# A change to a kernel

A Trainium2 kernel in raw Bass. Each change is traced through the code before it is run; then its result is given, and at the end why.

## The inputs

From the reference program:

~~~python
kernel_name = 'mk_adaln_d2_jaxref_r8_ebb0d4'
~~~

The reference program's inputs, by name, type and shape:

~~~text
L0_attn_x: float32 [4, 1024, 128]
L0_attn_context: float32 [2, 256, 128]
L0_attn_Wqkvu: float32 [512, 128]
L0_attn_bqkvu: float32 [512]
L0_attn_Wout: float32 [128, 128]
L0_attn_bout: float32 [128]
L0_attn_theta: float32 [16, 1, 8]
L0_attn_ln_w: float32 [128]
L0_attn_ln_b: float32 [128]
L0_ffn_Wg: float32 [128, 8]
L0_ffn_bg: float32 [8]
L0_ffn_W1: float32 [8, 128, 512]
L0_ffn_W2: float32 [8, 128, 512]
L0_ffn_W3: float32 [8, 512, 128]
L0_c: float32 [4, 128]
L0_wmod: float32 [128, 768]
L1_attn_Wq: float32 [128, 1024]
L1_attn_bq: float32 [1024]
L1_attn_Wk: float32 [128, 1024]
L1_attn_bk: float32 [1024]
L1_attn_Wv: float32 [128, 1024]
L1_attn_bv: float32 [1024]
L1_attn_Wo: float32 [1024, 128]
L1_attn_bo: float32 [128]
L1_ffn_router_w: float32 [128, 16]
L1_ffn_wg_r: float32 [16, 128, 32]
L1_ffn_wu_r: float32 [16, 128, 32]
L1_ffn_wd_r: float32 [16, 32, 128]
L1_ffn_wg_s: float32 [2, 128, 64]
L1_ffn_wu_s: float32 [2, 128, 64]
L1_ffn_wd_s: float32 [2, 64, 128]
L1_c: float32 [4, 128]
L1_wmod: float32 [128, 768]
~~~

## The kernel

This version passes the check below. Parts that the changes do not touch are left out, as marked.

~~~python
from contextlib import ExitStack
import numpy as np
import concourse.bass as bass
from concourse import mybir
from concourse.alu_op_type import AluOpType as ALU
ACT = mybir.ActivationFunctionType
F32 = mybir.dt.float32
F32R = mybir.dt.float32r
I32 = mybir.dt.int32
AX = mybir.AxisListType
P = 128
B, T, D = 4, 1024, 128
TB = T // P
NT = B * TB
G4 = 4
NGRP = NT // G4
# ... lines 17 to 20 left out
NSLOT = E0 * CAP
# ... lines 22 to 25 left out
NH, DH = 16, 64
HD = NH * DH
PH = NH // 4
E1, MR = 16, 32
NS, MS = 2, 64
MB = E1 * MR // P
# ... lines 32 to 38 left out
def rows(ap, count):
    p, w = ap.shape
    return ap.unsqueeze(1).to_broadcast([p, count, w])
class Steps:
    def __init__(self, sem):
        self.sem, self.n = sem, 0
    def did(self, ins):
        ins.then_inc(self.sem, 1)
        self.n += 1
        return self.n
# ... lines 49 to 55 left out
class Kernel:
    def __init__(self, nc, ctx, io):
        self.nc, self.ctx, self.io = nc, ctx, io
        self.mem, self.outer = ctx, []
        self.S = Semaphores(nc, ctx)
        self.pe, self.act, self.dve, self.pool, self.sp = nc.tensor, nc.scalar, nc.vector, nc.gpsimd, nc.sync
        self.psum = ctx.enter_context(nc.psum_tensor("psum", [P, 8, 512], F32))
        self.bank = [self.psum[:, i, :] for i in range(8)]
        self.vs = Steps(self.S["vector_step"])
        self.phases = 0
    def sb(self, name, shape, dt=F32):
        return self.mem.enter_context(self.nc.sbuf_tensor(f"sb_{name}", shape, dt))
# ... lines 68 to 79 left out
    def buffers(self):
        nc, io, sb = self.nc, self.io, self.sb
# ... lines 82 to 84 left out
        self.rowsb = sb("rows", [P, io["rows"].shape[1]])
# ... lines 86 to 91 left out
        self.h3T = sb("m_h3t", [P, NT * P])
# ... lines 93 to 95 left out
        for table, tile in ((CONSTS, self.consts), (COLS, self.cols), (ROWS, self.rowsb)):
            at = 0
# ... lines 98 to 101 left out
        self.chosen = nc.dram_tensor("chosen", [2 * NT * P, D], F32).ap()
    def stat_buffers(self, tag, n):
        sb = self.sb
# ... lines 105 to 107 left out
        sb = self.sb
# ... lines 109 to 111 left out
        self.LG = sb("lg", [P, NT, E0])
# ... lines 113 to 131 left out
        self.xn = sb("xn", [P, G4, D])
# ... lines 133 to 148 left out
    def l0_sync(self):
        sp, S, io = self.sp, self.S, self.io
# ... lines 151 to 166 left out
        part = NSLOT // 4
# ... lines 168 to 175 left out
        g, S = self.pool, self.S
# ... lines 177 to 191 left out
    def mod_tensor(self, lay):
        pe, S, bank, w = self.pe, self.S, self.bank, self.wmod[lay]
# ... lines 194 to 205 left out
        for b in range(B):
            first, second = bank[1 + 2 * (b % 2)], bank[(2, 0)[b % 2]]
# ... lines 208 to 214 left out
    def rotation_tensor(self):
        pe, S = self.pe, self.S
        pe.wait_ge(S["dma_consts"], 16)
        for k in range(2):
            pe.wait_ge(S["tok"], k + 1)
            for half in range(2):
                bk = self.bank[5 + half]
# ... lines 222 to 227 left out
        pe, S, bank = self.pe, self.S, self.bank
# ... lines 229 to 234 left out
        pe, S, bank = self.pe, self.S, self.bank
        pe.wait_ge(S["l0_hT"], g + 1)
        for j, bk in ((0, bank[3]), (1, bank[0])):
# ... lines 238 to 249 left out
        pe, S, bank = self.pe, self.S, self.bank
# ... lines 251 to 258 left out
        pe, S, bank = self.pe, self.S, self.bank
# ... lines 260 to 268 left out
        pe, S, bank = self.pe, self.S, self.bank
# ... lines 270 to 275 left out
        pe, S, bank = self.pe, self.S, self.bank
# ... lines 277 to 283 left out
        pe, S, bank = self.pe, self.S, self.bank
# ... lines 285 to 290 left out
        pe, S, bank = self.pe, self.S, self.bank
# ... lines 292 to 296 left out
    def route_tensor(self, b, g):
        pe, S, bank = self.pe, self.S, self.bank
# ... lines 299 to 301 left out
        at, w = 2 * D, TB * E0
# ... lines 303 to 306 left out
        pe, S = self.pe, self.S
# ... lines 308 to 340 left out
    def mod_scalar(self, lay):
        act, S, bank, mT, mB = self.act, self.S, self.bank, self.mT[lay], self.mB[lay]
        act.wait_ge(S["mod_T"], lay + 1)
        act.copy(mT[:], bank[0][:, 0:6 * B].rearrange("p (j b) -> p j b", j=6)).then_inc(S["mod_evT"], 1)
        for b in range(B):
            first, second = bank[1 + 2 * (b % 2)], bank[(2, 0)[b % 2]]
# ... lines 347 to 350 left out
        act, S = self.act, self.S
# ... lines 352 to 360 left out
        act, S = self.act, self.S
# ... lines 362 to 370 left out
        act, S, b = self.act, self.S, g // 2
# ... lines 372 to 376 left out
        act, S = self.act, self.S
# ... lines 378 to 381 left out
        act, S = self.act, self.S
# ... lines 383 to 388 left out
        act, S = self.act, self.S
# ... lines 390 to 397 left out
        act, S = self.act, self.S
# ... lines 399 to 403 left out
        act, S = self.act, self.S
# ... lines 405 to 413 left out
        act, S = self.act, self.S
# ... lines 415 to 418 left out
    def l0_scalar(self):
        act, S, io = self.act, self.S, self.io
# ... lines 421 to 452 left out
        v, vs = self.dve, self.vs
# ... lines 454 to 466 left out
    def stats(self, tiles, buf, at):
        v, vs = self.dve, self.vs
        st, mv, y, _, _, nm = buf
# ... lines 470 to 477 left out
    def mod_vector_first(self, lay):
        v, S = self.dve, self.S
        v.wait_ge(S["sc"], 1)
        v.wait_ge(S["mod_B"], lay * B)
        v.tensor_copy(self.scB[:], self.sc[:, lay, :].unsqueeze(2).to_broadcast([P, B, P])).then_inc(S["mod_scB"], 1)
    def mod_vector(self, lay):
        v, S, vs, mT, mB = self.dve, self.S, self.vs, self.mT[lay], self.mB[lay]
# ... lines 485 to 501 left out
        v, S, vs, th, cnt, r = self.dve, self.S, self.vs, self.th, self.cnt, self.tokT[1]
# ... lines 503 to 511 left out
        for part, src in ((C1, th), (C2, r), (C3, r)):
# ... lines 513 to 524 left out
    def l0_stats(self, b):
        v, S = self.dve, self.S
        v.wait_ge(S[f"dma_x{b}"], 16)
        at = slice(b * TB, (b + 1) * TB)
        self.stats([self.X[:, n, :] for n in range(b * TB, (b + 1) * TB)], self.stA, at).then_inc(S["ln1"], 1)
    def keys_biased(self, g):
        v, S = self.dve, self.S
        for j, bk in ((0, self.bank[3]), (1, self.bank[0])):
# ... lines 533 to 535 left out
            v.tensor_tensor(self.kv[:, 2 * j:2 * j + 2, :], bk.rearrange("p (a b) -> p a b", a=2),
                            rows(self.c["bkv"], 2), ALU.add).then_inc(S["l0_kvadd"], 1)
    def keys_rotated(self, g):
        v, S, half = self.dve, self.S, g % 2
# ... lines 540 to 545 left out
        v, S, b = self.dve, self.S, g // 2
        v.wait_ge(S["l0_state"], g + 1)
        both = self.bank[5][:, 0:2 * D].rearrange("p (k d) -> p k d", k=2)
# ... lines 549 to 554 left out
    def state_closed(self, b):
        v, S = self.dve, self.S
        v.wait_ge(S["l0_kva"], 2 * b + 2)
        v.wait_ge(S["l0_omm"], 2 * b)
        v.tensor_tensor(self.KVm[:], self.KVa[:], rows(self.c["headmask"], 2), ALU.mult).then_inc(S["l0_kvm"], 1)
    def out_weights(self, b):
        v, S, g = self.dve, self.S, self.gate[0, 2][:, b, :]
# ... lines 562 to 569 left out
        v, S, half = self.dve, self.S, g % 2
# ... lines 571 to 579 left out
        v, S = self.dve, self.S
# ... lines 581 to 585 left out
        v, S = self.dve, self.S
# ... lines 587 to 589 left out
    def output_added(self, g):
        v, S, bank = self.dve, self.S, self.bank
# ... lines 592 to 595 left out
        v.tensor_tensor(xs, xs, rows(self.gbo[:], G4), ALU.add).then_inc(S["l0_x"], 1)
    def input_stats(self, g):
        v, S = self.dve, self.S
        v.wait_ge(S["l0_x"], g + 1)
        v.wait_ge(S["l0_hn"], g)
        self.stats([self.X[:, g * G4 + i, :] for i in range(G4)], self.stC, slice(0, G4)).then_inc(S["ln3"], 1)
    def input_modulated(self, g):
        v, S, vs, b = self.dve, self.S, self.vs, g // 2
# ... lines 604 to 606 left out
        v.tensor_tensor(self.hm[:], self.hm[:], rows(self.mB[0][:, b, 3, :], G4), ALU.add).then_inc(S["l0_h2"], 1)
    def input_gated(self, g):
        v, S, bank = self.dve, self.S, self.bank
        v.wait_ge(S["l0_lgmm"], g + 1)
        v.tensor_tensor(self.LG[:, g * G4:(g + 1) * G4, :], bank[4][:, 0:G4 * E0].rearrange("p (a b) -> p a b", a=G4),
                        rows(self.c["bg"], G4), ALU.add).then_inc(S["l0_lg"], 1)
    def top2(self, buf, lg, oh, n, e, iota, top, first=None):
        v, vs = self.dve, self.vs
# ... lines 615 to 637 left out
        v, S = self.dve, self.S
# ... lines 639 to 644 left out
    def route_slots(self, b):
        v, S, vs = self.dve, self.S, self.vs
        bt = slice(b * TB, (b + 1) * TB)
        oh, seq, wk, pre, sf, sv, cum = self.oh, self.seq, self.rwk, self.pre, self.sf, self.sv, self.cum
        at, w = 2 * D, TB * E0
# ... lines 650 to 691 left out
        v, S, vs = self.dve, self.S, self.vs
# ... lines 693 to 744 left out
        sb = self.sb
# ... lines 746 to 756 left out
    def experts_sync(self):
        sp, S, io = self.sp, self.S, self.io
        def load_weights(e):
            i = e % 2
            sp.dma_start(self.w12[:, i, 0, :], io["w1"][e]).then_inc(S[f"dma_e_w{i}"], 16)
            sp.dma_start(self.w12[:, i, 1, :], io["w2"][e]).then_inc(S[f"dma_e_w{i}"], 16)
# ... lines 763 to 773 left out
        sp.dma_start(self.raw_kv[:], io["wkv1"]).then_inc(S["dma_wkv1"], 16)
        sp.dma_start(self.raw_gu[:], io["wgu"]).then_inc(S["dma_wgu"], 16)
        sp.dma_start(self.raw_q[:].rearrange("p h d -> p (h d)"), io["wq1"]).then_inc(S["dma_wq1"], 16)
        self.load_wo(0)
        self.load_wo(1)
        sp.dma_start(self.csQ[:].rearrange("p k t -> p (k t)"), io["csq"].to_broadcast([P, 2 * T])
# ... lines 780 to 786 stand in the diff
        for e in range(E0):
# ... lines 788 to 796 left out
    def experts_gpsimd(self):
        g, S = self.pool, self.S
        g.wait_ge(S["dma_zeroed"], 2 * B * 16)
        for e in range(E0):
            g.wait_ge(S["e_row"], e + 1)
            g.wait_ge(S["e_y"], e + 1)
            for a in range(ST):
                g.indirect_dma_start(out=self.chosen, out_offset=bass.IndirectOffsetOnAxis(
                    ap=self.row[:, e % 2, a:a + 1], axis=0), in_=self.ey[:, e % 2, a, :], in_offset=None,
                    bounds_check=2 * NT * P - 1, oob_is_err=False).then_inc(S[f"dma_e_y{e % 2}"], 16)
    def slots_tensor(self, e):
        pe, S, bank, i = self.pe, self.S, self.bank, e % 2
        pe.wait_ge(S[f"dma_e_x{i}"], 16 * (e // 2 + 1))
        pe.wait_ge(S["e_xT"], e)
        for a in range(ST):
            bk, col = (6, a) if a < 4 else (7, 0)
            ins = pe.transpose(bank[bk][:, col * P:(col + 1) * P], self.xe[:, i, a, 0:D], self.c["ident"])
        ins.then_inc(S["e_tr"], 1)
    def experts_tensor(self):
        pe, S, bank = self.pe, self.S, self.bank
        three = ((0, 0), (0, 1), (1, 0))
        self.slots_tensor(0)
        for e in range(E0):
# ... lines 820 to 837 left out
            for a in range(ST):
                bk, col = (4, a) if a < 4 else (5, 0)
# ... lines 840 to 843 left out
    def weights_scalar(self, e, m):
        act, S, i = self.act, self.S, e % 2
# ... lines 846 to 849 left out
        act.copy(self.ews[:, i, 0, :, cols], self.w12[:, i, :, cols]).then_inc(S["e_wh"], 1)
    def weights_vector(self, e, m):
        v, S, i = self.dve, self.S, e % 2
# ... lines 853 to 856 left out
    def experts_scalar(self):
        act, S, bank = self.act, self.S, self.bank
# ... lines 859 to 863 left out
        for e in range(E0):
            for m in range(NB):
# ... lines 866 to 873 left out
                if e and m % 2 == 0:
                    for name, hi, raw, _ in split[:1]:
                        act.wait_ge(S[f"dma_{name}"], 16)
                        act.copy(hi, raw).then_inc(S["w_high"], 1)
# ... lines 878 to 895 left out
        v, S, vs, i = self.dve, self.S, self.vs, e % 2
        both = self.psum[:, 6:8, :].rearrange("p k x -> p (k x)")[:, 0:CAP]
# ... lines 898 to 911 left out
        v, S, vs, bank = self.dve, self.S, self.vs, self.bank
# ... lines 913 to 942 left out
    def l1_weights(self):
        sb = self.sb
        self.Wkv = [sb(f"wkv{k}", [P, 2, HD], F32R) for k in range(2)]
# ... lines 946 to 952 stand in the diff
    def l1_buffers(self):
        sb = self.sb
# ... lines 955 to 963 stand in the diff
        self.Kb = twice("kb", [P, 2 * PH, DH])
# ... lines 965 to 973 stand in the diff
        self.xn1 = sb("a_xn", [P, G4, D])
        self.st1, self.st3 = (self.stat_buffers(f"s{x}", G4) for x in "13")
    def l1_sync(self):
        sp, S, io = self.sp, self.S, self.io
        rows_of = self.chosen.rearrange("(k n p) d -> p k n d", k=2, p=P)
        for i in range(2):
# ... lines 980 to 992 stand in the diff
    def keys_tensor(self, i, kv):
        pe, S, n, h = self.pe, self.S, i // 2, i % 2
        hs, at = self.hs1[(n // G4) % 2], (n % G4) * P
# ... lines 996 to 1001 left out
        for k, (part, ws) in enumerate(((0, 0), (1, 0), (0, 1))):
            ins = pe.matmul(self.bank[0], hs[:, part, at:at + P], self.Wkv[ws][:, h, w], start=(k == 0), stop=(k == 2))
        ins.then_inc(S["c_V" if kv else "c_K"], 1)
    def keys_turned1(self, i, xadd, h1, h3, lg):
# ... lines 1006 to 1011 stand in the diff
                               self.Kb[i % 2][:, 2 * j:2 * j + 2, :].rearrange("p h d -> p (h d)"), self.c["ident"])
        ins.then_inc(S["c_KT"], 1)
    def bank1_read(self, xadd, h1, h3, lg):
        pe, S = self.pe, self.S
        pe.wait_ge(S["c_x"], xadd)
# ... lines 1017 to 1027 stand in the diff
        ins.then_inc(S["c_Q"], 1)
# ... lines 1029 to 1121 stand in the diff
                            start=True, stop=True)
        ins.then_inc(S["c_lgmm"], 1)
    def l1_tensor(self):
        pe, S = self.pe, self.S
        steps = 2 * NT
# ... lines 1127 to 1134 stand in the diff
        for i in range(-2, steps + 1):
            if known(i + 2):
                self.keys_tensor(i + 2, 0)
# ... lines 1138 to 1169 stand in the diff
        act.wait_ge(S["c_S"], max(0, i - 1))
        act.activation(self.KT[i % 2][:].rearrange("p j t -> p (j t)"), self.bank[1], ACT.Relu
                       ).then_inc(S["c_KTc"], 1)
    def queries_scalar(self, m, j, bk):
# ... lines 1174 to 1201 stand in the diff
        act.wait_ge(S["c_ln" + sem], m + 1)
        act.wait_ge(S["c_xT1"], turned1)
# ... lines 1204 to 1209 left out
        act, S, b = self.act, self.S, m // 2
# ... lines 1211 to 1219 left out
        act, S, b = self.act, self.S, m // 2
# ... lines 1221 to 1223 left out
    def l1_scalar(self):
        S = self.S
        steps = 2 * NT
        known = lambda i: 0 <= i < steps
# ... lines 1228 to 1231 left out
        self.tiles_normed(1, self.xn1, self.st1, "1", 1, 0)
        for i in range(-2, steps + 1):
            if known(i + 1):
                self.keys_scalar(i + 1)
            if 0 <= i and i // 8 + 1 < NGRP:
# ... lines 1237 to 1244 stand in the diff
                self.tiles_normed(i // 8 + 2, self.xn1, self.st1, "1", i // 8 + 2, max(0, i // 8 - 1))
            if known(i) and i % 8 == 6 and i >= 8:
                self.tiles_normed(i // 8 - 1, self.xn1, self.st3, "3", min(NGRP, i // 8 + 3), i // 8 - 1)
            if known(i) and i % 8 == 7 and i >= 8:
                self.tiles_scaled3(i // 8 - 1)
# ... lines 1250 to 1256 stand in the diff
            eng.tensor_tensor(G[:, k, :, :], G[:, k, :, :], self.w0[k][:, at].unsqueeze(2).to_broadcast([P, G4, D]),
                              ALU.mult).then_inc(S["c_mix"], 1)
        eng.wait_ge(S["c_mix"], 4 * m + 2)
        eng.tensor_tensor(G[:, 0, :, :], G[:, 0, :, :], G[:, 1, :, :], ALU.add).then_inc(S["c_mix"], 1)
# ... lines 1261 to 1264 left out
        eng.tensor_tensor(self.X[:, at, :], self.X[:, at, :], G[:, 0, :, :], ALU.add).then_inc(S["c_mixed"], 1)
    def stats_parts(self, m, stats, sem, ready):
        v, S, vs = self.dve, self.S, self.vs
        st, mv, y, h, t, nm = stats
# ... lines 1269 to 1297 left out
        S, hs = self.S, self.hs1[m % 2]
        eng.wait_ge(S["c_h1"], m + 1)
        eng.tensor_tensor(hs[:, 1, :], self.hT1[:], hs[:, 0, :].bitcast(F32), ALU.subtract).then_inc(S["c_hl"], 1)
    def keys_vector(self, i):
# ... lines 1302 to 1308 stand in the diff
        v, S, h = self.dve, self.S, i % 2
        v.wait_ge(S["c_V"], i + 1)
# ... lines 1311 to 1313 left out
                        ).then_inc(S["c_Va"], 1)
    def scores_vector(self, i):
# ... lines 1316 to 1347 stand in the diff
        v.wait_ge(S["c_Y"], n + 1)
        v.wait_ge(S["c_xb"], n // G4 + 1)
        v.tensor_tensor(x, self.bank[1][:, 0:D], x, ALU.add).then_inc(S["c_x"], 1)
    def logits_vector(self, m):
        v, S = self.dve, self.S
        v.wait_ge(S["c_lgmm"], m + 1)
        v.tensor_copy(self.lg1[:, m * G4:(m + 1) * G4, :].rearrange("p n e -> p (n e)"), self.bank[1][:, 0:G4 * E1]
                      ).then_inc(S["c_lg"], 1)
    def l1_vector(self):
        v, S, vs = self.dve, self.S, self.vs
        steps = 2 * NT
        known = lambda i: 0 <= i < steps
# ... lines 1360 to 1368 left out
        for i in range(-2, steps + 1):
            if i >= 0 and i % 8 == 2 and i // 8 + 2 < NGRP:
                parts = self.stats_parts(i // 8 + 2, self.st1, "1", ("c_mixed", i // 8 + 3))
            if i >= 8 and i % 8 == 4:
                some(parts, 30)
                parts = self.stats_parts(i // 8 - 1, self.st3, "3", ("c_x", 4 * (i // 8)))
            if i % 8 == 0 and i >= 16:
# ... lines 1376 to 1383 stand in the diff
            if known(i + 2):
# ... lines 1385 to 1412 stand in the diff
        g.wait_ge(S["c_xn1"], m + 1)
        g.tensor_tensor(self.X[:, at, :], self.X[:, at, :], rows(self.gbo1[:, b, :], G4), ALU.add
                        ).then_inc(S["c_xb"], 1)
    def gate_out(self, b):
        g, S = self.pool, self.S
# ... lines 1418 to 1420 left out
    def l1_gpsimd(self):
        g, S = self.pool, self.S
        steps = 2 * NT
# ... lines 1424 to 1430 stand in the diff
        self.gate_out(1)
# ... lines 1432 to 1434 left out
        for i in range(-2, steps):
# ... lines 1436 to 1443 left out
            if i in (25, 41):
# ... lines 1445 to 1450 stand in the diff
        self.hs3 = each("hs", [P, 2, G4 * P], F32R)
        self.hd3 = each("hd", [P, MB + 1, G4 * P])
# ... lines 1453 to 1462 left out
        pe, S, bank, hs, k = self.pe, self.S, self.bank, self.hs3[gi % 2], j % 2
# ... lines 1464 to 1472 left out
        pe, S = self.pe, self.S
# ... lines 1474 to 1478 left out
    def comb_tensor(self, q):
        pe, S = self.pe, self.S
        bk = self.bank[6 + q % 2]
# ... lines 1482 to 1488 left out
    def down_tensor(self, gi):
        pe, S, bank, hd = self.pe, self.S, self.bank, self.hd3[gi % 2]
        pe.wait_ge(S["m_hc"], MB * (gi + 1))
        pe.wait_ge(S["m_h"], (MB + 1) * (gi + 1))
        pe.wait_ge(S["m_y"], gi)
        pe.wait_ge(S["m_ct"], NGRP)
        for t in range(G4):
            for blk in range(MB + 1):
                ins = pe.matmul(bank[6][:, t * P:(t + 1) * P], hd[:, blk, t * P:(t + 1) * P], self.Wd[:, blk, :],
                                start=(blk == 0), stop=(blk == MB))
# ... lines 1499 to 1505 stand in the diff
        for blk in range(MB):
# ... lines 1507 to 1518 left out
        act, S, k = self.act, self.S, j % 2
# ... lines 1520 to 1523 left out
    def split_scalar(self, gi):
        act, S = self.act, self.S
        act.wait_ge(S["m_up"], (MB + 1) * max(0, gi - 1))
        act.copy(self.hs3[gi % 2][:, 0, :], self.h3T[:, gi * G4 * P:(gi + 1) * G4 * P]).then_inc(S["m_hh"], 1)
    def comb_scalar(self, q):
        act, S = self.act, self.S
# ... lines 1530 to 1533 left out
        act, S = self.act, self.S
# ... lines 1535 to 1549 left out
        v, S, k = self.dve, self.S, j % 2
# ... lines 1551 to 1556 left out
    def weight_vector(self, gi, blk, k):
        v, S, hd = self.dve, self.S, self.hd3[gi % 2][:, blk, :]
        v.wait_ge(S["m_h"], gi * (MB + 1) + blk + 2)
        v.wait_ge(S["m_ce"], gi * MB + blk + 1)
        v.tensor_tensor(hd, self.bank[4 + k], hd, ALU.mult).then_inc(S["m_hc"], 1)
    def split_vector(self, gi):
        v, S, hs = self.dve, self.S, self.hs3[gi % 2]
# ... lines 1564 to 1566 left out
    def down_vector(self, gi):
        v, S, vs = self.dve, self.S, self.vs
# ... lines 1569 to 1571 left out
        v.tensor_tensor(self.yo[:], self.bank[6].rearrange("p (n d) -> p n d", d=D),
                        rows(self.gate[1, 5][:, b, :], G4), ALU.mult).then_inc(S["m_y"], 1)
        v.wait_ge(S["m_y"], gi + 1)
        x = self.X[:, n0:n0 + G4, :]
# ... lines 1576 to 1583 stand in the diff
        k = vs.did(v.tensor_tensor(self.dl1[:], self.lg1[:], self.top1[0][:].unsqueeze(2).to_broadcast([P, NT, E1]),
                                   ALU.subtract))
# ... lines 1586 to 1591 stand in the diff
        k = vs.did(v.scalar_tensor_tensor(z[:], z[:], 1e-9, w2[:], ALU.mult, ALU.add))
# ... lines 1593 to 1608 left out
    def moe_vector(self):
# ... lines 1610 to 1625 left out
                    self.split_vector(gi + 1)
# ... lines 1627 to 1632 stand in the diff
            sp.dma_start(out[:, gi * G4:(gi + 1) * G4, :], self.X[:, gi * G4:(gi + 1) * G4, :]
# ... lines 1634 to 1672 left out
def build(nc, io):
# ... lines 1674 to 1680 stand in the diff
def layout(i):
    f = {k: np.asarray(a) for k, a in i.items()}
# ... lines 1683 to 1685 left out
    consts = np.concatenate([
        j[:, None] + P * np.arange(NT)[None, :], np.eye(P), (j[:, None] // 8 == j[None, :] // 8), (j[:, None] <= j[None, :]), np.ones((P, P)),
# ... lines 1688 to 1694 stand in the diff
    cols = np.concatenate([
# ... lines 1696 to 1700 left out
    return {
        "x": f["L0_attn_x"], "cols": cols, "consts": consts, "rows": rws,
        "wmod0": f["L0_wmod"], "wmod1": f["L1_wmod"], "w0": f["L0_attn_Wqkvu"].T, "wo0": f["L0_attn_Wout"].T,
        "csq": np.concatenate([cs, sn])[None, :].astype(np.float32),
# ... lines 1705 to 1711 stand in the diff
        "wd": np.concatenate([f["L1_ffn_wd_r"].reshape(E1 * MR, D), f["L1_ffn_wd_s"].reshape(NS * MS, D)]),
# ... lines 1713 to 1716 left out
def kernel(**inputs):
# ... lines 1718 to 1720 left out
    arrays, io = {}, {}
    for name, a in layout(inputs).items():
        arrays[f"in_{name}"] = np.ascontiguousarray(a)
        io[name] = nc.dram_tensor(f"in_{name}", a.shape, mybir.dt.from_np(a.dtype), kind="ExternalInput").ap()
    io["out"] = nc.dram_tensor("out", (B, T, D), F32, kind="ExternalOutput").ap()
# ... lines 1726 to 1728 left out
~~~

## The check

Each version is built for the chip and then run in the instruction-level simulator with its race detector on. The run must end, and the outputs must be finite and agree with the reference within bounds. A version can fail by a data race, a semaphore race, a deadlock, NaN or inf, wrong values, a read of memory that it has not written, or a refusal by the build. The simulator fills memory that was never written with NaN and refuses most reads of bytes that still belong to an earlier tile.

## Change 1, to the kernel above

~~~diff
--- before.py
+++ after.py
@@ -780,7 +780,6 @@
                      ).then_inc(S["dma_l1"], 16)
         sp.dma_start(self.Wr[:], io["wr"]).then_inc(S["dma_l1"], 16)
         sp.dma_start(self.Wd[:], io["wd"].rearrange("(m p) d -> p m d", p=P)).then_inc(S["dma_l1"], 16)
-        sp.dma_start(self.ex_in[:], io["expand"]).then_inc(S["dma_l1"], 16)
         sp.wait_ge(S["dma_dispatched"], 2 * NT * 16)
         load_slots(0)
         load_slots(1)
@@ -946,7 +945,6 @@
         self.Wgus = [sb(f"wgus{k}", [P, 2, (MB + 1) * P], F32R) for k in range(2)]
         self.Wd = sb("m_wd", [P, MB + 1, D])
         self.Wr = sb("m_wr", [P, E1])
-        self.ex_in = sb("m_ex0", [2 * E1, MB * P])
         self.Wq = [sb(f"a_wq{k}", [P, 2, HD // 2], F32R) for k in range(2)]
         self.Wog = [sb(f"a_wo{k}", [P, HD // P, D]) for k in range(2)]
         self.csQ = sb("a_csq", [P, 2, T])
@@ -955,9 +953,11 @@
         self.lg1 = sb("m_lg", [P, NT, E1])
         self.phase()
         twice = lambda name, shape, dt=F32, count=2: [sb(f"a_{name}{i}", shape, dt) for i in range(count)]
-        self.G = twice("g", [P, 2, G4, D])
+        self.G = sb("a_g", [P, 2, G4, D])
+        self.G1 = self.h3T[:, 2048:2048 + 2 * G4 * D].rearrange("p (k a d) -> p k a d", k=2, d=D)
         self.gbo1 = self.rowsb[:, 0:B * D].rearrange("p (b d) -> p b d", b=B)
-        self.state = sb("a_state", [P, NH // 2, 2, DH + 1])
+        self.state = twice("state", [P, PH, 2, DH + 1], F32, 3)
+        self.mid = sb("a_mid", [P, PH, 2, DH + 1])
         room = self.H2[:].rearrange("p n d -> p (n d)")[:, 0:NH // 2 * G4 * P]
         self.Qp = [sb("a_qp", [P, NH // 2, G4 * P])[:], room.rearrange("p (j t) -> p j t", j=NH // 2)]
         self.Qr = twice("qr", [P, 2, PH, P])
@@ -965,9 +965,9 @@
         self.Kr = twice("kr", [P, 2, 2 * PH, DH])
         self.Va = twice("va", [P, 2 * PH, DH + 1], F32, 3)
         self.KT = twice("kt", [P, PH, P])
-        self.Sm = sb("a_sm", [P, 2, PH, P])
+        self.Sm = sb("a_sm", [P, 2, PH, DH])
         self.den = sb("a_den", [P, 2, PH])
-        self.O = sb("a_o", [P, 2 * PH, DH])
+        self.O = sb("a_o", [P, 2, PH, DH])
         self.oT1 = sb("a_ot", [P, HD // P, P])
         self.hT1 = sb("a_ht", [P, G4 * P])
         self.hs1 = twice("hs", [P, 2, G4 * P], F32R)
@@ -980,13 +980,15 @@
             sp.wait_ge(S[f"dma_e_y{i}"], 16 * ST * E0 // 2)
         for m in range(NGRP):
             if m >= 2:
-                sp.wait_ge(S["c_mixed"], m - 1)
+                sp.wait_ge(S["c_mixed"], 1 if m == 2 else m)
             for k in range(2):
-                sp.dma_start(self.G[m % 2][:, k, :, :], rows_of[:, k, m * G4:(m + 1) * G4, :]
+                sp.dma_start(self.rows_of(m)[:, k, :, :], rows_of[:, k, m * G4:(m + 1) * G4, :]
                              ).then_inc(S[f"dma_g{m % 2}"], 16)
             if m in (4, 6):
                 sp.wait_ge(S["c_Y"], TB * (m // 2 - 1))
                 self.load_wo(m // 2)
+    def rows_of(self, m):
+        return self.G1 if m == 1 else self.G[:]
     def load_wo(self, b):
         self.sp.dma_start(self.Wog[b % 2][:], self.io["wo1"].rearrange("(m p) d -> p m d", p=P)
                           ).then_inc(self.S[f"dma_wo1_{b % 2}"], 16)
@@ -1006,6 +1008,7 @@
         pe, S = self.pe, self.S
         pe.wait_ge(S["c_Kb"], i + 1)
         pe.wait_ge(S["c_KTc"], i)
+        pe.wait_ge(S["c_state"], max(0, 2 * i - 1))
         self.bank1_read(xadd, h1, h3, lg)
         for j in range(PH):
             ins = pe.transpose(self.bank[1][:, j * P:(j + 1) * P],
@@ -1017,11 +1020,11 @@
         pe.wait_ge(S["c_h1"], h1)
         pe.wait_ge(S["c_h3"], h3)
         pe.wait_ge(S["c_lg"], lg)
-    def queries_block(self, m, j, bk, queries, states):
+    def queries_block(self, m, j, bk, queries, scores):
         pe, S, hs = self.pe, self.S, self.hs1[m % 2]
         pe.wait_ge(S["c_hl"], m + 1)
         pe.wait_ge(S["c_Qp"], queries)
-        pe.wait_ge(S["c_state"], states)
+        pe.wait_ge(S["c_Sm"], scores)
         for k, (ws, part) in enumerate(((0, 0), (0, 1), (1, 0))):
             ins = pe.matmul(self.bank[bk], self.Wq[ws][:, j // PH, (j % PH) * P:(j % PH + 1) * P], hs[:, part, :], start=(k == 0),
                             stop=(k == 2))
@@ -1029,93 +1032,104 @@
     def outputs_turned(self, i):
         pe, S = self.pe, self.S
         pe.wait_ge(S["c_On"], i + 1)
-        pe.wait_ge(S["c_state"], self.updates(i + 1))
-        pe.wait_ge(S["c_OTc"], i)
-        if i == 0:
-            pe.wait_ge(S["c_Qp"], 8)
-        for j in range(PH):
-            ins = pe.transpose(self.bank[6][:, j * P:(j + 1) * P],
-                               self.O[:, 2 * j:2 * j + 2, :].rearrange("p h d -> p (h d)"), self.c["ident"])
+        pe.wait_ge(S["c_Sm"], i + 1)
+        for q in range(2):
+            for x in range(2):
+                at = (2 * q + x) * P
+                ins = pe.transpose(self.bank[3][:, at:at + P],
+                                   self.O[:, q, 2 * x:2 * x + 2, :].rearrange("p j d -> p (j d)"), self.c["ident"])
         ins.then_inc(S["c_OT"], 1)
     def scores_tensor(self, i):
         pe, S, h, at = self.pe, self.S, i % 2, (i // 2) % G4 * P
         KT, Qp = self.KT[i % 2], self.Qp[(i // 8) % 2]
         pe.wait_ge(S["c_KTc"], i + 1)
-        pe.wait_ge(S["c_Qp"], 8 * (i // 8) + 4 * (h + 1))
-        pe.wait_ge(S["c_Sm"], i)
+        pe.wait_ge(S["c_Qp"], max(8 * (i // 8) + 4 * (h + 1), min(8 * NGRP, i + 9)))
+        pe.wait_ge(S["c_OTc"], i)
         for j in range(PH):
-            for r in range(2):
-                for q in range(2):
-                    p = slice(q * DH, (q + 1) * DH)
-                    ins = pe.matmul(self.bank[2 + q][r * DH:(r + 1) * DH, j * P:(j + 1) * P],
-                                    KT[p, j, r * DH:(r + 1) * DH], Qp[p, PH * h + j, at:at + P],
-                                    start=True, stop=True)
+            for q in range(2):
+                for r in range(2):
+                    p, t = slice(q * DH, (q + 1) * DH), slice(r * DH, (r + 1) * DH)
+                    ins = pe.matmul(self.bank[2 + q][t, j * DH:(j + 1) * DH], KT[p, j, t],
+                                    Qp[p, PH * h + j, at + r * DH:at + (r + 1) * DH], start=True, stop=True)
         ins.then_inc(S["c_S"], 1)
     def inter_tensor(self, i):
-        pe, S, h = self.pe, self.S, i % 2
-        Qr = self.Qr[i % 2]
+        pe, S, first = self.pe, self.S, (i // 2) % TB == 0
+        Qr, states = self.Qr[i % 2], (self.state[i % 3], self.mid)
         pe.wait_ge(S["c_On"], i)
-        if (i // 2) % TB == 0:
-            return
-        pe.wait_ge(S["c_Qr"], self.inters(i + 1))
-        pe.wait_ge(S["c_state"], self.updates(i - 1))
+        pe.wait_ge(S["c_Qr"], i + 1)
+        pe.wait_ge(S["c_state"], 2 * i + 2)
         for j in range(PH):
             for k in range(2):
-                for r in range(2):
+                for r in range(1 if first else 0, 2):
                     for q in range(2):
-                        p = slice(q * DH, (q + 1) * DH)
-                        ins = pe.matmul(self.bank[4 + q][r * DH:(r + 1) * DH, j * 65:(j + 1) * 65],
-                                        Qr[p, k, j, r * DH:(r + 1) * DH], self.state[p, PH * h + j, k, :],
+                        p, c = slice(q * DH, (q + 1) * DH), r ^ q
+                        ins = pe.matmul(self.bank[4 + q][c * DH:(c + 1) * DH, j * 65:(j + 1) * 65],
+                                        Qr[p, k, j, r * DH:(r + 1) * DH], states[r][p, j, k, :],
                                         start=(j == 0 and k == 0), stop=False, skip_group_check=True)
         ins.then_inc(S["c_inter"], 1)
-    def update_tensor(self, i):
-        pe, S = self.pe, self.S
+    def update_tensor(self, i, xadd, h1, h3, lg):
+        pe, S, last = self.pe, self.S, (i // 2) % TB == TB - 1
         Kr, Va = self.Kr[i % 2], self.Va[i % 3]
         pe.wait_ge(S["c_Va"], i + 1)
-        if (i // 2) % TB == TB - 1:
-            return
-        pe.wait_ge(S["c_Kr"], self.updates(i + 1))
-        pe.wait_ge(S["c_OTc"], i)
-        pe.wait_ge(S["c_Qp"], min(8 * NGRP, i + 9))
-        for j in range(PH):
+        pe.wait_ge(S["c_Kr"], i + 1)
+        pe.wait_ge(S["c_state"], 2 * i)
+        pe.wait_ge(S["c_KTc"], min(2 * NT, i + 1))
+        self.bank1_read(xadd, h1, h3, lg)
+        if i == 0:
+            pe.wait_ge(S["c_Qp"], 8)
+        for s in range(PH):
             for k in range(2):
-                for q in range(2):
-                    at = (j % 2) * 130 + k * 65
-                    ins = pe.matmul(self.bank[6 + j // 2][q * DH:(q + 1) * DH, at:at + 65], Kr[:, k, 2 * j + q, :],
-                                    Va[:, 2 * j + q, :], start=True, stop=True)
+                for r in range(2):
+                    if last and r == 1:
+                        continue
+                    j, t = (s + 3 * r) % PH, slice(r * DH, (r + 1) * DH)
+                    bk, at = (6 + r, j * 130 + k * 65) if j < 3 else (1, r * 130 + k * 65)
+                    if not last and (j, r, k) == (3, 0, 0):
+                        pe.wait_ge(S["c_U4"], i + 1 - 2 * (i // (2 * TB)))
+                    for q in range(2):
+                        ins = pe.matmul(self.bank[bk][q * DH:(q + 1) * DH, at:at + 65], Kr[t, k, 2 * j + q, :],
+                                        Va[t, 2 * j + q, :], start=True, stop=True)
+                    if (j, r, k) == (3, 1, 1):
+                        ins.then_inc(S["c_U4"], 1)
         ins.then_inc(S["c_U"], 1)
     def intra_tensor(self, i):
         pe, S, first = self.pe, self.S, (i // 2) % TB == 0
         Va = self.Va[i % 3]
         pe.wait_ge(S["c_Sm"], i + 1)
+        pe.wait_ge(S["c_inter"], i + 1)
         for j in range(PH):
             for q in range(2):
                 for r in range(2):
-                    ins = pe.matmul(self.bank[4 + q][r * DH:(r + 1) * DH, j * 65:(j + 1) * 65],
-                                    self.Sm[:, q, j, r * DH:(r + 1) * DH], Va[:, 2 * j + q, :],
-                                    start=(first and j == 0), stop=True, skip_group_check=True)
+                    t, c = slice(r * DH, (r + 1) * DH), r ^ q
+                    ins = pe.matmul(self.bank[4 + q][c * DH:(c + 1) * DH, j * 65:(j + 1) * 65], self.Sm[t, q, j, :],
+                                    Va[t, 2 * j + q, :], start=(first and r == 0 and j == 0), stop=True,
+                                    skip_group_check=True)
         ins.then_inc(S["c_I"], 1)
     def output1_tensor(self, n, h1, h3, lg):
         pe, S, b = self.pe, self.S, n // TB
         pe.wait_ge(S["c_OTc"], 2 * n + 2)
         pe.wait_ge(S["c_KTc"], min(2 * NT, 2 * n + 4))
+        pe.wait_ge(S["c_state"], min(4 * NT, 4 * n + 5))
         pe.wait_ge(S["c_Wog"], b + 1)
         self.bank1_read(n, h1, h3, lg)
         for m in range(HD // P):
             ins = pe.matmul(self.bank[1][:, 0:D], self.oT1[:, m, :], self.Wog[b % 2][:, m, :], start=(m == 0),
                             stop=(m == HD // P - 1))
         ins.then_inc(S["c_Y"], 1)
-    def tiles_turned(self, xn, sem, m, KT, xadd, h1, h3, lg):
+    def tiles_turned(self, xn, sem, m, KT, states, xadd, h1, h3, lg):
         pe, S = self.pe, self.S
         pe.wait_ge(S[sem], m + 1)
         pe.wait_ge(S["c_KTc"], KT)
+        pe.wait_ge(S["c_state"], states)
         self.bank1_read(xadd, h1, h3, lg)
         for t in range(G4):
             ins = pe.transpose(self.bank[1][:, t * P:(t + 1) * P], xn[:, t, :], self.c["ident"])
         ins.then_inc(S["c_xT" + sem[-1]], 1)
-    def logits_tensor(self, m):
+    def logits_tensor(self, m, xadd, states):
         pe, S = self.pe, self.S
         pe.wait_ge(S["c_h3"], m + 1)
+        pe.wait_ge(S["c_x"], xadd)
+        pe.wait_ge(S["c_state"], states)
         for t in range(G4):
             n = m * G4 + t
             ins = pe.matmul(self.bank[1][:, t * E1:(t + 1) * E1], self.h3T[:, n * P:(n + 1) * P], self.Wr[:],
@@ -1127,8 +1141,8 @@
         known = lambda i: 0 <= i < steps
         xadd = h1 = h3 = lg = 0
         pe.wait_ge(S["c_setup"], 3)
-        pe.wait_ge(S["dma_l1"], 4 * 16)
-        self.tiles_turned(self.xn1, "c_xn1", 0, 0, 0, 0, 0, 0)
+        pe.wait_ge(S["dma_l1"], 3 * 16)
+        self.tiles_turned(self.xn1, "c_xn1", 0, 0, 0, 0, 0, 0, 0)
         h1 += 1
         for j in range(8):
             self.queries_block(0, j, 6 + j % 2, max(0, j - 1), 0)
@@ -1138,32 +1152,34 @@
             if known(i + 1):
                 self.keys_turned1(i + 1, xadd, h1, h3, lg)
             if 0 <= i and i // 8 + 1 < NGRP:
-                self.queries_block(i // 8 + 1, i % 8, 7, i + 8, self.updates(i))
+                self.queries_block(i // 8 + 1, i % 8, 2, i + 8, i)
             if known(i - 1):
                 self.outputs_turned(i - 1)
             if known(i + 2):
                 self.keys_tensor(i + 2, 1)
             if i == -1 or (known(i) and i % 8 == 5 and i // 8 + 2 < NGRP):
                 m = i // 8 + 2
-                self.tiles_turned(self.xn1, "c_xn1", m, min(steps, i + 2), xadd, h1, h3, lg)
+                self.tiles_turned(self.xn1, "c_xn1", m, min(steps, i + 2), max(0, 2 * i + 1), xadd, h1, h3, lg)
                 h1 += 1
             if known(i) and i % 8 == 7 and i >= 8:
                 m = i // 8 - 1
-                self.tiles_turned(self.xn1, "c_xn3", m, min(steps, i + 2), xadd, h1, h3, lg)
+                self.tiles_turned(self.xn1, "c_xn3", m, min(steps, i + 2), max(0, 2 * i + 1), xadd, h1, h3, lg)
                 h3 += 1
-            if known(i):
-                self.scores_tensor(i)
-                self.inter_tensor(i)
-                self.update_tensor(i)
-                self.intra_tensor(i)
             if i >= 2 and i % 2 == 0:
                 self.output1_tensor((i - 2) // 2, h1, h3, lg)
                 xadd += 1
             if known(i) and i % 8 == 7 and i >= 8:
-                self.logits_tensor(i // 8 - 1)
+                self.logits_tensor(i // 8 - 1, xadd, 2 * i + 1)
                 lg += 1
-        self.tiles_turned(self.xn1, "c_xn3", NGRP - 1, steps, xadd, h1, h3, lg)
-        self.logits_tensor(NGRP - 1)
+            if known(i):
+                self.scores_tensor(i)
+                self.inter_tensor(i)
+            if known(i + 1):
+                self.update_tensor(i + 1, xadd, h1, h3, lg)
+            if known(i):
+                self.intra_tensor(i)
+        self.tiles_turned(self.xn1, "c_xn3", NGRP - 1, steps, 2 * steps, xadd, h1, h3, lg)
+        self.logits_tensor(NGRP - 1, xadd, 2 * steps)
     def keys_scalar(self, i):
         act, S = self.act, self.S
         act.wait_ge(S["c_KT"], i + 1)
@@ -1174,28 +1190,25 @@
         act, S = self.act, self.S
         act.wait_ge(S["c_Q"], 8 * m + j + 1)
         act.wait_ge(S["c_S"], max(0, 8 * (m - 1)))
-        act.wait_ge(S["c_Qr"], self.inters(8 * (m - 1)))
+        act.wait_ge(S["c_Qr"], max(0, 8 * (m - 1)))
         act.activation(self.Qp[m % 2][:, j, :], self.bank[bk], ACT.Relu, bias=self.c["bq1"][:, j:j + 1]
                        ).then_inc(S["c_Qp"], 1)
     def outputs_scalar(self, i):
         act, S, h = self.act, self.S, i % 2
         act.wait_ge(S["c_OT"], i + 1)
         act.wait_ge(S["c_Y"], i // 2)
-        act.copy(self.oT1[:, PH * h:PH * (h + 1), :].rearrange("p j t -> p (j t)"), self.bank[6]
-                 ).then_inc(S["c_OTc"], 1)
+        out, got = self.oT1[:, PH * h:PH * (h + 1), :], self.bank[3].rearrange("p (m t) -> p m t", t=P)
+        act.copy(out[:, 0:2, :], got[:, 0:2, :])
+        act.copy(out[:, 2:4, 0:DH], got[:, 2:4, DH:P])
+        act.copy(out[:, 2:4, DH:P], got[:, 2:4, 0:DH]).then_inc(S["c_OTc"], 1)
     def keys_rotated1(self, i):
         act, S, n = self.act, self.S, i // 2
-        if n % TB == TB - 1:
-            return
         act.wait_ge(S["c_Kb"], i + 1)
-        act.wait_ge(S["c_U"], self.updates(i - 1))
+        act.wait_ge(S["c_U"], max(0, i - 1))
         for k in range(2):
             ins = act.activation(self.Kr[i % 2][:, k, :, :], self.Kb[i % 2][:], ACT.Relu,
                                  scale=self.c[("cos1", "sin1")[k]][:, n:n + 1])
         ins.then_inc(S["c_Kr"], 1)
-    def updates(self, i):
-        i = max(0, i)
-        return i - sum(1 for x in range(i) if (x // 2) % TB == TB - 1)
     def tiles_normed(self, m, xn, stats, sem, turned1, turned3):
         act, S = self.act, self.S
         _, _, y, _, _, nm = stats
@@ -1237,8 +1250,8 @@
                 self.queries_scalar(i // 8 + 1, i % 8, 7)
             if known(i - 1):
                 self.outputs_scalar(i - 1)
-            if known(i + 1):
-                self.keys_rotated1(i + 1)
+            if known(i + 2):
+                self.keys_rotated1(i + 2)
             if i == -1 or (known(i) and i % 8 == 5 and i // 8 + 2 < NGRP):
                 self.tiles_scaled1(i // 8 + 2)
             if known(i) and i % 8 == 4 and i // 8 + 2 < NGRP:
@@ -1250,7 +1263,7 @@
         self.tiles_normed(NGRP - 1, self.xn1, self.st3, "3", NGRP, NGRP - 1)
         self.tiles_scaled3(NGRP - 1)
     def mix(self, eng, m):
-        S, G, b = self.S, self.G[m % 2], m // 2
+        S, G, b = self.S, self.rows_of(m), m // 2
         at = slice(m * G4, (m + 1) * G4)
         eng.wait_ge(S[f"dma_g{m % 2}"], 32 * (m // 2 + 1))
         for k in range(2):
@@ -1302,7 +1315,7 @@
         v, S, h = self.dve, self.S, i % 2
         v.wait_ge(S["c_K"], i + 1)
         v.wait_ge(S["c_KT"], max(0, i - 1))
-        v.wait_ge(S["c_Kr"], self.updates(i - 1))
+        v.wait_ge(S["c_Kr"], max(0, i - 1))
         v.tensor_tensor(self.Kb[i % 2][:].rearrange("p h d -> p (h d)"), self.bank[0],
                         self.c["bk1"][:, h * 512:(h + 1) * 512], ALU.add).then_inc(S["c_Kb"], 1)
     def values_vector(self, i):
@@ -1316,32 +1329,41 @@
         v, S = self.dve, self.S
         v.wait_ge(S["c_S"], i + 1)
         v.wait_ge(S["c_I"], i)
-        v.tensor_tensor(self.Sm[:].rearrange("p q j t -> p (q j) t"),
-                        self.psum[:, 2:4, :].rearrange("p q (j t) -> p (q j) t", t=P),
-                        rows(self.c["cosmask"], 2 * PH), ALU.mult).then_inc(S["c_Sm"], 1)
+        v.tensor_tensor(self.Sm[:], self.psum[:, 2:4, 0:PH * DH].rearrange("p q (j t) -> p q j t", t=DH),
+                        self.c["cosmask"].unsqueeze(1).unsqueeze(1).to_broadcast([P, 2, PH, DH]), ALU.mult
+                        ).then_inc(S["c_Sm"], 1)
     def state_vector(self, i):
-        v, S, h, c = self.dve, self.S, i % 2, (i // 2) % TB
-        if c == TB - 1:
+        v, S, vs, c = self.dve, self.S, self.vs, (i // 2) % TB
+        three = lambda buf: buf[:, 0:3, :, :].rearrange("p j k d -> p (j k d)")
+        fourth = lambda buf: buf[:, 3, :, :].rearrange("p k d -> p (k d)")
+        state, mid, new = self.state[i % 3], self.mid, self.state[(i + 2) % 3]
+        last = c == TB - 1
+        v.wait_ge(S["c_U"], i + 1)
+        for part, u in ((fourth, self.bank[1][:, 0:130]), (three, self.bank[6][:, 0:390])):
+            if c == 0:
+                ins = v.tensor_copy(part(mid), u)
+            else:
+                ins = v.tensor_tensor(part(mid), u, part(state), ALU.add)
+            if last:
+                ins.then_inc(S["c_state"], 1)
+            else:
+                k = vs.did(ins)
+        if last:
             return
-        v.wait_ge(S["c_U"], self.updates(i + 1))
-        st = self.state[:, PH * h:PH * (h + 1), :, :].rearrange("p (x j) k d -> p x (j k d)", x=2)
-        u = self.psum[:, 6:8, 0:260]
-        if c == 0:
-            v.tensor_copy(st, u).then_inc(S["c_state"], 1)
-        else:
-            v.wait_ge(S["c_state"], self.updates(i))
-            v.tensor_tensor(st, u, st, ALU.add).then_inc(S["c_state"], 1)
+        v.wait_ge(vs.sem, k)
+        v.tensor_tensor(fourth(new), self.bank[1][:, 130:260], fourth(mid), ALU.add).then_inc(S["c_state"], 1)
+        v.tensor_tensor(three(new), self.bank[7][:, 0:390], three(mid), ALU.add).then_inc(S["c_state"], 1)
     def outputs_vector(self, i):
         v, S, vs = self.dve, self.S, self.vs
-        o = self.psum[:, 4:6, 0:260].rearrange("p q (j d) -> p q j d", d=65)
+        o = self.psum[:, 4:6, 0:260].rearrange("p r (x d) -> p r x d", d=65)
         v.wait_ge(S["c_I"], i + 1)
         k = vs.did(v.tensor_scalar(self.den[:], o[:, :, :, DH], 1e-6, None, ALU.max))
         v.wait_ge(vs.sem, k)
         k = vs.did(v.reciprocal(self.den[:], self.den[:]))
         v.wait_ge(vs.sem, k)
         v.wait_ge(S["c_OT"], i)
-        v.tensor_tensor(self.O[:].rearrange("p (j q) d -> p q j d", q=2), o[:, :, :, 0:DH],
-                        self.den[:].unsqueeze(3).to_broadcast([P, 2, PH, DH]), ALU.mult).then_inc(S["c_On"], 1)
+        v.tensor_tensor(self.O[:], o[:, :, :, 0:DH], self.den[:].unsqueeze(3).to_broadcast([P, 2, PH, DH]), ALU.mult
+                        ).then_inc(S["c_On"], 1)
     def output1_vector(self, n):
         v, S = self.dve, self.S
         x = self.X[:, n, :]
@@ -1376,8 +1398,6 @@
                 self.logits_vector(i // 8 - 2)
             if known(i - 1):
                 self.outputs_vector(i - 1)
-            if i >= 3 and i % 2 == 1:
-                self.output1_vector((i - 3) // 2)
             if known(i + 2):
                 self.keys_vector(i + 2)
             some(parts, 2)
@@ -1385,28 +1405,26 @@
                 self.values_vector(i + 2)
             if i == -1:
                 self.low_part(v, 1)
+            if i >= 2 and i % 2 == 0:
+                self.output1_vector((i - 2) // 2)
             if known(i):
                 self.scores_vector(i)
             some(parts, 2)
-            if known(i):
-                self.state_vector(i)
-        self.output1_vector(NT - 1)
+            if known(i + 1):
+                self.state_vector(i + 1)
         some(self.stats_parts(NGRP - 1, self.st3, "3", ("c_x", NT)), 30)
         self.logits_vector(NGRP - 1)
     def queries_gpsimd(self, i):
         g, S, h, n = self.pool, self.S, i % 2, i // 2
         c = n % TB
-        if c == 0:
-            return
+        t = slice(DH if c == 0 else 0, P)
         g.wait_ge(S["c_Qp"], 8 * (i // 8) + 4 * (h + 1))
-        g.wait_ge(S["c_inter"], self.inters(i - 1))
-        qp = self.Qp[(i // 8) % 2][:, PH * h:PH * (h + 1), (n % G4) * P:(n % G4 + 1) * P]
+        g.wait_ge(S["c_inter"], max(0, i - 1))
+        qp = self.Qp[(i // 8) % 2][:, PH * h:PH * (h + 1), (n % G4) * P + t.start:(n % G4 + 1) * P]
         for k in range(2):
-            ins = g.tensor_tensor(self.Qr[i % 2][:, k, :, :], qp, rows(self.csQ[:, k, c * P:(c + 1) * P], PH), ALU.mult)
+            ins = g.tensor_tensor(self.Qr[i % 2][:, k, :, t], qp, rows(self.csQ[:, k, c * P + t.start:(c + 1) * P], PH),
+                                  ALU.mult)
         ins.then_inc(S["c_Qr"], 1)
-    def inters(self, i):
-        i = max(0, i)
-        return i - sum(1 for x in range(i) if (x // 2) % TB == 0)
     def bias_added(self, m):
         g, S, b = self.pool, self.S, m // 2
         at = slice(m * G4, (m + 1) * G4)
@@ -1424,7 +1442,7 @@
         known = lambda i: 0 <= i < steps
         for va in self.Va:
             g.memset(va[:, :, DH], 1.0).then_inc(S["c_setup"], 1)
-        g.wait_ge(S["dma_l1"], 4 * 16)
+        g.wait_ge(S["dma_l1"], 3 * 16)
         g.wait_ge(S["dma_rows1"], 16)
         g.tensor_tensor(self.gbo1, rows(self.c["bo1"], B), self.gate[1, 2][:], ALU.mult).then_inc(S["c_setup"], 1)
         self.gate_out(0)
@@ -1445,6 +1463,7 @@
                 self.gate_out((i + 7) // 16)
     def moe_buffers(self):
         sb = self.sb
+        self.ex_in = sb("m_ex0", [2 * E1, MB * P])
         self.ex = sb("m_ex", [2 * E1, MB * P], F32R)
         each = lambda name, shape, dt=F32: [sb(f"m_{name}{i}", shape, dt) for i in range(2)]
         self.sg3 = each("sg", [P, G4 * P])
@@ -1499,7 +1518,7 @@
         ins.then_inc(S["m_down"], 1)
     def moe_tensor(self):
         pe, S = self.pe, self.S
-        pe.wait_ge(S["dma_l1"], 4 * 16)
+        pe.wait_ge(S["dma_l1"], 3 * 16)
         for j in range(MB + 1):
             self.gate_up_tensor(0, j)
         self.comb_tensor(0)
@@ -1576,8 +1595,6 @@
         v.tensor_tensor(x, x, self.yo[:], ALU.add).then_inc(S["m_x"], 1)
     def weights1_vector(self):
         v, S, vs = self.dve, self.S, self.vs
-        v.wait_ge(S["dma_l1"], 4 * 16)
-        v.tensor_copy(self.ex[:], self.ex_in[:])
         v.wait_ge(S["c_lg"], NGRP)
         self.top2(self.t1, self.lg1[:], [o[:] for o in self.oh1], NT, E1, self.c["iota16"],
                   [t[:] for t in self.top1])
@@ -1586,6 +1603,8 @@
         v.tensor_tensor(self.w2[:], self.top1[1][:], self.top1[0][:], ALU.subtract).then_inc(S["m_d2"], 1)
     def weights2_vector(self):
         v, S, vs, z, w1, w2, cm = self.dve, self.S, self.vs, self.z1, self.w1, self.w2, self.cm1
+        v.wait_ge(S["dma_l1"], 4 * 16)
+        v.tensor_copy(self.ex[:], self.ex_in[:])
         v.wait_ge(S["m_exp"], 1)
         k = vs.did(v.tensor_reduce(z[:], self.dl1[:], AX.X, ALU.add))
         v.wait_ge(vs.sem, k)
@@ -1627,6 +1646,7 @@
         self.down_vector(NGRP - 1)
     def moe_sync(self):
         sp, S = self.sp, self.S
+        sp.dma_start(self.ex_in[:], self.io["expand"]).then_inc(S["dma_l1"], 16)
         out = self.io["out"].rearrange("b (c p) d -> p (b c) d", p=P)
         for gi in range(NGRP):
             sp.wait_ge(S["m_x"], gi + 1)
@@ -1674,7 +1694,7 @@
     with ExitStack() as ctx:
         Kernel(nc, ctx, io).build()
 CONSTS = [("token", NT), ("ident", P), ("headmask", P), ("upto", P), ("ones", P), ("pos", TB), ("iota8", E0), ("iota16", E1),
-          ("cos1", NT), ("sin1", NT), ("cosmask", P), ("quarter", 1)]
+          ("cos1", NT), ("sin1", NT), ("cosmask", DH), ("quarter", 1)]
 COLS = [("cT", 2 * B), ("bq", 1), ("bu", 1), ("lnw", 1), ("lnb", 1), ("bq1", NH // 2)]
 EARLY_ROWS = 4
 ROWS = [("theta", D), ("bkv", 2 * D), ("bout", D), ("bg", E0), ("bk1", HD), ("bv1", HD), ("bo1", D)]
@@ -1688,7 +1708,7 @@
         j[:, None] + P * np.arange(TB)[None, :],
         np.broadcast_to(np.arange(E0)[None, :], (P, E0)), np.broadcast_to(np.arange(E1)[None, :], (P, E1)),
         np.tile(cs.reshape(TB, P).T, (1, B)), np.tile(sn.reshape(TB, P).T, (1, B)),
-        np.where(j[:, None] <= j[None, :], np.cos(np.pi / (2.0 * T) * (j[None, :] - j[:, None])), 0.0),
+        np.where(j[:, None] % DH <= j[None, 0:DH], np.cos(np.pi / (2.0 * T) * (j[None, 0:DH] - j[:, None] % DH)), 0.0),
         np.full((P, 1), np.pi / 2),
     ], axis=1).astype(np.float32)
     bqkvu = f["L0_attn_bqkvu"]
@@ -1705,7 +1725,7 @@
         "wq1": f["L1_attn_Wq"],
         "wkv1": np.concatenate([f["L1_attn_Wk"].reshape(D, 2, HD // 2), f["L1_attn_Wv"].reshape(D, 2, HD // 2)],
                                axis=2),
-        "wo1": f["L1_attn_Wo"],
+        "wo1": f["L1_attn_Wo"].reshape(2, 2, 2, 2, DH, D).transpose(0, 3, 1, 2, 4, 5).reshape(HD, D),
         "wgu": np.stack([np.concatenate([f[f"L1_ffn_w{k}_r"].transpose(1, 0, 2).reshape(D, E1 * MR),
                                          f[f"L1_ffn_w{k}_s"].transpose(1, 0, 2).reshape(D, NS * MS)], axis=1)
                          for k in "gu"], axis=1),
~~~

### Trace

1. The diff, hunk by hunk.
- `experts_sync`, `l1_weights`, `moe_buffers`, `moe_sync`: the `ex_in` buffer and its DMA move to the last phase. `dma_l1` waits become 3*16, and the one that keeps 4*16 moves to `weights2_vector`.
- `l1_buffers`: one `G`, with `G1` a view of `h3T`; three `state` buffers plus `mid`; smaller `Sm`; `O` reordered.
- `l1_sync`: DMA target `self.rows_of(m)`, new `c_mixed` waits.
- PE: `keys_turned1` gains a `c_state` wait. `queries_block` waits on `c_Sm`. Outputs are turned in bank 3. Scores, inter, update and intra work on 64-token halves, with the new semaphore `c_U4` and banks 1, 6, 7 for updates. Later users of bank 1 wait on `c_state`.
- `l1_tensor`: loop queries go to bank 2, and `update_tensor(i + 1)` runs one step ahead.
- ACT: counts changed, three output copies, `keys_rotated1(i + 2)`.
- DVE: new masks, two-stage state, `output1_vector` moved.
- Pool: queries are rotated for every step.
- Layout: `cosmask` of width 64, `wo1` rows permuted.

2. Gathered rows. `G1` takes columns 2048..3071 of `h3T`, which is 4096 wide; these belong to tiles 16..23, groups 4 and 5. m=2 reuses `G` after `c_mixed` 1 (group 0), m=3 after 3, m=4 after 4. The local `rows_of` and the method `self.rows_of` are distinct names. Any other alias of `h3T` is in lines left out.

3. State over time. For i=0 (c=0), `mid` is copied from banks 1 and 6, and `state[2]` gets bank 7 and bank 1's second part plus `mid`. For i=2, `state[2]` is read as the old value. The direct `c_state` wait on DVE is gone, so is that read ordered? `update_tensor(2)` waits `c_state` >= 4, and its `c_U` releases `state_vector(2)`, so an ordered path remains. `state_vector(i+1)` overwrites `mid` after `c_U` i+2. On PE, `inter_tensor(i)` comes before `update_tensor(i+1)`, and the Trainium skill's tensor-engine page has matmuls completing in program order. The reader of `mid` is finished.

4. State counts. A non-last step increments `c_state` twice, at the two `new` writes; a last step increments twice at `mid`. Hence 2i+2 after step i, as `inter_tensor` expects. For bank 1, `keys_turned1(i)` needs 2i-1: the bank-1 part is the first increment of step i-1 in both branches.

5. Row tiles in the update. Bank 6 gets r=0 and bank 7 gets r=1, but bank 1 gets both. The order for s=0 is j=0 with r=0, then j=3 with r=1, whose k=1 pass increments `c_U4`. At s=3, j=3 with r=0 waits `i + 1 - 2 * (i // (2 * TB))`. At i=0 that is 1; at i=16 it is 15, which equals 14 earlier increments plus this one. Steps 14 and 15 skip r=1 and the wait. The count is reachable and separates the row tiles. Columns reach 390 in banks 6 and 7, and 260 in bank 1.

6. Intra and inter. Inter uses row tile q for bank 4+q. Intra uses row tile r, placing it on partitions c = r^q. In bank 4, row tile 0 lands on half 0 and row tile 1 on half 1; bank 5 is mirrored. The two therefore use different quadrants, and the `c_inter` wait divides the two phases. For a first chunk, inter starts only c for r=1, and intra's `start=(first and r == 0 and j == 0)` starts the other half. The accumulation bits stay consistent.

7. Output permutation. Bank 5 has its token halves swapped; ACT copies `got[:, 2:4, DH:P]` into `out[:, 2:4, 0:DH]` and the reverse. Block 2q+x holds heads 2(2x+jj)+q. The `wo1` reshape is (half, x, jj, q, d), transposed to (half, q, x, jj, d). These match.

8. The query blocks need both ends checked. The PE side is now `self.queries_block(i // 8 + 1, i % 8, 2, i + 8, i)`, whose matmuls write `self.bank[bk]`, bank 2. The reader is `queries_scalar(self, m, j, bk)`, with `act.activation(self.Qp[m % 2][:, j, :], self.bank[bk], ACT.Relu, ...)`. Is its call changed? The ACT hunk at 1237 shows `self.queries_scalar(i // 8 + 1, i % 8, 7)` as an unchanged context line. ACT therefore reads bank 7 while the product lies in bank 2.

9. First trip, i=0. Before the loop, block 7 of group 0 filled all 512 columns of bank 7. At i=-1, `update_tensor(0)` replaced columns 0..389 with state increments. At i=0 PE writes group 1's block 0 to bank 2 and raises `c_Q` to 9. ACT waits `c_Q` >= 9 and writes relu(bank 7 + `bq1`) into `Qp[1][:, 0, :]`. Those are key-value sums in columns 0..389 and an old query block in 390..511. Every word was written and is finite. Bank 2's product is never used, and its columns 0..255 are then overwritten by `scores_tensor(0)`.

10. Is this first a race? `update_tensor(0)` precedes `queries_block(1, 0)` on PE, so its write is complete when `c_Q` reaches 9. The next writer of bank 7, `update_tensor(1)`, follows `scores_tensor(0)`, which waits `c_Qp` >= max(4, 9) = 9, the ACT increment itself. Middle trip i=20: the wait is `c_Qp` >= 29, and `update_tensor(21)` is behind it. Last trip i=55: 64, the same. Write and read are ordered every time. What remains is ACT reading bank 7 against DVE reading it in `state_vector(i)`: `queries_block(1, 0)` has only `c_state` >= 1 behind it, while the bank-7 read is the second increment. Two reads are no memory data race, but the Trainium skill's PSUM page says reads against reads in one bank and quadrant can collide, so a bank conflict is possible on some schedules.

11. Does it stop the run? All counts (`c_Q`, `c_Qp`, `c_Sm`) advance whatever the data. `update_tensor(i+1)` needs `c_Kr` i+2, issued by ACT one iteration earlier through `keys_rotated1(i + 2)`. `output1_tensor(31)` at i=64 waits min(128, 129) = 128, which step 63 supplies. No cycle appears.

12. Effect on values. Groups 1 to 7 (tiles 4..31) take all eight query blocks from bank 7. Scores and inter terms use these, giving wrong attention for 28 of 32 tiles. The denominator is clamped by `ALU.max` with 1e-6, so the reciprocal is finite. The wrong attention enters X, changes the normalised rows, router logits and MoE output.

13. Moved expand matrix. `ex_in` is loaded in `moe_sync` and copied after `dma_l1` >= 64 in `weights2_vector`, so the copy follows the load. The phase boundary code is left out.

14. Ranking. The bank 2 against bank 7 mismatch is certain on every schedule and yields finite wrong data. The read-read overlap of step 10 is only possible. The forecast is a run that ends with outputs far from the reference.

Verdict before the run: it gives wrong values (chance of passing: 3 in 100).

### Result

The version failed with a data race.

~~~text
PsumBankConflict: PSUM bank conflict (core 0): Activation READ(psum) and the earlier DVE READ(psum) both use PSUM bank 7, partitions 0-31, and nothing orders them: the earlier instruction is DVE instruction #1005 and engine Activation is only synchronized with DVE instructions through #1004.
Prior Instruction I-15325 : DVE TensorTensor out=[dt.float32@sb_a_state2_set:[[520, 128], [1, 390]]] in=[dt.float32@psum_set+3584:[[4096, 128], [1, 390]], dt.float32@sb_a_mid_set:[[520, 128], [1, 390]]] op=AluOpType.add  update:S[c_state]++1
Current Instruction I-14086 : ACT Activation wait:S[c_Qr]>=0 out=[dt.float32@sb_h2_set:[[4160, 128], [1, 512]]] in=[dt.float32@psum_set+3584:[[4096, 128], [1, 512]], dt.float32@sb_cols_set+12:[[20, 128], [1, 1]], 1, 0] func=ActivationFunctionType.Relu  update:S[c_Qp]++1
~~~

## Trying a fix

Steps 8 and 10 found it: I-14086 is ACT's `queries_scalar` on bank 7, I-15325 DVE's bank-7 read for `state[2]`. ACT must read bank 2. Step 11 missed a cycle: `update_tensor(16)` needs `c_lg` 1, yet `state_vector(16)` precedes `logits_vector(0)`; that read must move ahead.

~~~diff
--- before.py
+++ after.py
@@ -1248,5 +1248,5 @@
                 self.keys_scalar(i + 1)
             if 0 <= i and i // 8 + 1 < NGRP:
-                self.queries_scalar(i // 8 + 1, i % 8, 7)
+                self.queries_scalar(i // 8 + 1, i % 8, 2)
             if known(i - 1):
                 self.outputs_scalar(i - 1)
@@ -1395,6 +1395,4 @@
                 some(parts, 30)
                 parts = self.stats_parts(i // 8 - 1, self.st3, "3", ("c_x", 4 * (i // 8)))
-            if i % 8 == 0 and i >= 16:
-                self.logits_vector(i // 8 - 2)
             if known(i - 1):
                 self.outputs_vector(i - 1)
@@ -1411,4 +1409,6 @@
                 self.scores_vector(i)
             some(parts, 2)
+            if known(i) and i % 8 == 7 and i >= 8:
+                self.logits_vector(i // 8 - 1)
             if known(i + 1):
                 self.state_vector(i + 1)
~~~

Bank 2 is written after `c_Sm` i and reused by scores only after `c_Qp` i+9, so ACT's read is ordered and sees the query product. The logits are now read at i = 15, 23 to 63, after `logits_tensor` and before `state_vector(i + 1)`; the counts still run 1 to 7, and the eighth follows the loop. Left-out Pool and statistics lines could hide another wait cycle, and the memory moved between phases remains a smaller risk. Chance of passing: 82 in 100.

The patched version passed the check.

The pass confirms that the three edits together build, end and give values within bounds; the patched version was not run on a chip. They cure the fault: ACT reads the bank that PE fills. The deadlock was read from the code and never shown by a run, and neither part was tested alone. The logits read now sits before `state_vector(i + 1)`, so that update also waits for it in DVE order. Nothing of the change is taken back.

## Why change 1 failed

The deciding rule is in the message and on the Trainium skill's PSUM page: two engines may not be unordered on one bank and quadrant, reads included. Before the change, bank 7 was safe. `queries_block` waited for `c_state` at `self.updates(i)`, and `update_tensor` waited for `c_Qp`.

The second fault falls under another rule: an engine must not wait for an increment that another engine issues only after it has itself waited for the work held back. At i=15 PE sets `lg` to 1 and calls `update_tensor(16, ...)`, whose `bank1_read` waits for `c_lg` >= 1. DVE waits in `state_vector(16)` for `c_U` >= 17, and would reach `logits_vector(0)` only at i=16. Before the change, the first wait for that `c_lg` was in `keys_turned1(17)`, at i=16, and held back nothing that DVE needed before its logits read.

A chip is harmed: an overlapping ACT and DVE read raises `PSUM_COLLISION` and mostly returns wrong data. Without overlap, ACT still takes state sums for queries. In either case the wait cycle at i=15 would keep the kernel from ending.

The trace in hindsight. Step 10 found the reported pair and its missing increment, but step 14 ranked it as "only possible". Here the order is missing at the first trip and is reported there, before any output is compared. Step 14's forecast of a run that ends is false as well: without the report, the wait cycle at i=15 would have stopped it. The single `c_state` >= 1 in step 10 already showed the missing order at the first trip.

Step 11, "No cycle appears", is false: it tested `c_Kr` and the last trip but never `c_lg`, which `update_tensor` gained through `bank1_read`. The deadlock at i=15 was not run, because the bank conflict came first.

Step 12's wrong values would thus not reach an output. The bank mismatch of step 8 is real, and the patched version removes it.

To carry over. When a producer moves to another PSUM bank, check that its reader moves too, and treat any unordered pair of accesses, reads included, by different engines to one bank and quadrant as a fault, met at the first trip that lacks the order. When an update is issued one iteration earlier, follow each wait it gained, such as `c_lg`, to the place in the other engine's loop where it is met.
